# Reordering of the first blocks of the context projection, and wider score buffering for the last attention head

A Trainium2 kernel in raw Bass, reviewed for correctness before it was run.

## The reference

~~~python
import numpy as np
import jax
import jax.numpy as jnp
def _softmax(x, axis=-1):
    return jax.nn.softmax(x, axis=axis)
def _gelu(x):
    return jax.nn.gelu(x, approximate=True)
def _silu(x):
    return jax.nn.silu(x)
def _sigmoid(x):
    return jax.nn.sigmoid(x)
def _layernorm(x, axis=-1, eps=1e-05):
    m = jnp.mean(x, axis=axis, keepdims=True)
    v = jnp.var(x, axis=axis, keepdims=True)
    return (x - m) / jnp.sqrt(v + eps)
def _scatter_add(tgt, idx, src, axis=0):
    return tgt.at[idx].add(src)
def _segment_sum(src, seg, n):
    return jax.ops.segment_sum(src, seg, n)
kernel_name = 'mk_perceiver_d1_seqx_r2_c4324b'
def setup_inputs(seed: int=0):
    np.random.seed(seed)
    _w = jnp.asarray
    def _rec_inputs():
        import jax
        import jax.numpy as jnp
        _rk = jax.random.key(seed)
        x = -0.0002928 + 1 * jax.random.normal(jax.random.fold_in(_rk, 1), (1, 512, 512), jnp.float32)
        _lenS = 512 - jax.random.randint(jax.random.fold_in(_rk, 7), (1,), 0, max(1, 512 // 4) + 1, jnp.int32)
        _lenS2 = 8192 - jax.random.randint(jax.random.fold_in(_rk, 8), (1,), 0, max(1, 8192 // 4) + 1, jnp.int32)
        _ctx_1024P = jax.random.normal(jax.random.fold_in(_rk, 11), (1, 16, 512), jnp.float32)
        _ctx_1024c = jax.random.dirichlet(jax.random.fold_in(_rk, 511), 0.3 * jnp.ones((16,), jnp.float32), (1, 8192))
        _ctx_1024t = jnp.einsum('bsk,bkd->bsd', _ctx_1024c, _ctx_1024P)
        _ctx_1024t = _ctx_1024t * jax.lax.rsqrt(jnp.mean(jnp.square(_ctx_1024t)) + 1e-12) * 0.953939
        ctx_1024 = -1.39393e-06 + 0.999914 * (_ctx_1024t + 0.3 * jax.random.normal(jax.random.fold_in(_rk, 611), (1, 8192, 512), jnp.float32))
        return (x, ctx_1024)
    x, ctx_1024 = _rec_inputs()
    def _L0_xattn_setup():
        import jax, jax.numpy as jnp
        import numpy as np
        D_MODEL = 512
        NUM_HEADS = 16
        HEAD_DIM = D_MODEL // NUM_HEADS
        key = jax.random.key(seed)
        ks = jax.random.split(key, 11)
        B, S = (2, 1024)
        scale = 1.0 / np.sqrt(D_MODEL)
        inp = {'query': jax.random.normal(ks[0], (B, S, D_MODEL), jnp.float32), 'key': jax.random.normal(ks[1], (B, S, D_MODEL), jnp.float32), 'value': jax.random.normal(ks[2], (B, S, D_MODEL), jnp.float32), 'Wq': jax.random.normal(ks[3], (D_MODEL, D_MODEL), jnp.float32) * scale, 'bq': jnp.zeros((D_MODEL,), jnp.float32), 'Wk': jax.random.normal(ks[4], (D_MODEL, D_MODEL), jnp.float32) * scale, 'bk': jnp.zeros((D_MODEL,), jnp.float32), 'Wv': jax.random.normal(ks[5], (D_MODEL, D_MODEL), jnp.float32) * scale, 'bv': jnp.zeros((D_MODEL,), jnp.float32), 'Wo': jax.random.normal(ks[6], (D_MODEL, D_MODEL), jnp.float32) * scale, 'bo': jnp.zeros((D_MODEL,), jnp.float32)}
        return inp
    _L0_xattn_all = _L0_xattn_setup()
    _L0_xattn_in = {k: v for k, v in _L0_xattn_all.items() if k in ('Wq', 'bq', 'Wk', 'bk', 'Wv', 'bv', 'Wo', 'bo')}
    del _L0_xattn_all
    def _L0_attn_setup():
        import jax, jax.numpy as jnp
        import numpy as np
        NUM_HEADS = 16
        EMBED_DIM = 512
        def _linear_attention(x, Wq, bq, Wk, bk, Wv, bv, Wo, bo):
            B, S, D = x.shape
            H = NUM_HEADS
            hd = D // H
            v = (x @ Wv + bv).reshape(B, S, H, hd)
            q = (x @ Wq + bq).reshape(B, S, H, hd)
            k = (x @ Wk + bk).reshape(B, S, H, hd)
            q = jax.nn.elu(q) + 1.0
            k = jax.nn.elu(k) + 1.0
            qT = q.transpose(1, 0, 2, 3)
            kT = k.transpose(1, 0, 2, 3)
            vT = v.transpose(1, 0, 2, 3)
            s0 = jnp.zeros((B, H, hd, hd), dtype=x.dtype)
            z0 = jnp.zeros((B, H, hd), dtype=x.dtype)
            def step(carry, qkv):
                s, z = carry
                q_i, k_i, v_i = qkv
                s = s + jnp.einsum('bhd,bhm->bhdm', k_i, v_i)
                z = z + k_i
                qs = jnp.einsum('bhd,bhdm->bhm', q_i, s)
                qz = jnp.einsum('bhd,bhd->bh', q_i, z)[..., None]
                return ((s, z), qs / (qz + 1e-06))
            (_, _), values = jax.lax.scan(step, (s0, z0), (qT, kT, vT))
            values = values.transpose(1, 0, 2, 3).reshape(B, S, D)
            return values @ Wo + bo
        key = jax.random.key(seed)
        ks = jax.random.split(key, 6)
        B, S, D = (4, 1024, EMBED_DIM)
        sc = 1.0 / np.sqrt(D)
        return {'x': jax.random.normal(ks[0], (B, S, D), dtype=jnp.float32), 'mask': jnp.ones((B, S), dtype=jnp.int32), 'Wq': jax.random.normal(ks[1], (D, D), dtype=jnp.float32) * sc, 'bq': jnp.zeros((D,), dtype=jnp.float32), 'Wk': jax.random.normal(ks[2], (D, D), dtype=jnp.float32) * sc, 'bk': jnp.zeros((D,), dtype=jnp.float32), 'Wv': jax.random.normal(ks[3], (D, D), dtype=jnp.float32) * sc, 'bv': jnp.zeros((D,), dtype=jnp.float32), 'Wo': jax.random.normal(ks[4], (D, D), dtype=jnp.float32) * sc, 'bo': jnp.zeros((D,), dtype=jnp.float32)}
    _L0_attn_all = _L0_attn_setup()
    _L0_attn_in = {k: v for k, v in _L0_attn_all.items() if k in ('mask', 'Wq', 'bq', 'Wk', 'bk', 'Wv', 'bv', 'Wo', 'bo')}
    del _L0_attn_all
    def _L0_ffn_setup():
        import jax, jax.numpy as jnp
        import numpy as np
        TOP_K = 2
        EPS = 1e-10
        key = jax.random.key(seed)
        k1, k2, k3, k4 = jax.random.split(key, 4)
        B, S, H, E = (4, 1024, 512, 8)
        tokens = jax.random.normal(k1, (B, S, H), dtype=jnp.float32)
        router_w = jax.random.normal(k2, (E, H), dtype=jnp.float32) * (1.0 / np.sqrt(H))
        router_b = jax.random.normal(k3, (E,), dtype=jnp.float32) * 0.01
        expert_weights = jax.random.normal(k4, (E, H, H), dtype=jnp.float32) * (1.0 / np.sqrt(H))
        return {'tokens': tokens, 'router_w': router_w, 'router_b': router_b, 'expert_weights': expert_weights}
    _L0_ffn_all = _L0_ffn_setup()
    _L0_ffn_in = {k: v for k, v in _L0_ffn_all.items() if k in ('router_w', 'router_b', 'expert_weights')}
    del _L0_ffn_all
    return {'x': x, 'ctx_1024': ctx_1024, 'L0_xattn_Wq': _L0_xattn_in['Wq'], 'L0_xattn_bq': _L0_xattn_in['bq'], 'L0_xattn_Wk': _L0_xattn_in['Wk'], 'L0_xattn_bk': _L0_xattn_in['bk'], 'L0_xattn_Wv': _L0_xattn_in['Wv'], 'L0_xattn_bv': _L0_xattn_in['bv'], 'L0_xattn_Wo': _L0_xattn_in['Wo'], 'L0_xattn_bo': _L0_xattn_in['bo'], 'L0_attn_mask': _L0_attn_in['mask'], 'L0_attn_Wq': _L0_attn_in['Wq'], 'L0_attn_bq': _L0_attn_in['bq'], 'L0_attn_Wk': _L0_attn_in['Wk'], 'L0_attn_bk': _L0_attn_in['bk'], 'L0_attn_Wv': _L0_attn_in['Wv'], 'L0_attn_bv': _L0_attn_in['bv'], 'L0_attn_Wo': _L0_attn_in['Wo'], 'L0_attn_bo': _L0_attn_in['bo'], 'L0_ffn_router_w': _L0_ffn_in['router_w'], 'L0_ffn_router_b': _L0_ffn_in['router_b'], 'L0_ffn_expert_weights': _L0_ffn_in['expert_weights']}
def reference(x, ctx_1024, L0_xattn_Wq, L0_xattn_bq, L0_xattn_Wk, L0_xattn_bk, L0_xattn_Wv, L0_xattn_bv, L0_xattn_Wo, L0_xattn_bo, L0_attn_mask, L0_attn_Wq, L0_attn_bq, L0_attn_Wk, L0_attn_bk, L0_attn_Wv, L0_attn_bv, L0_attn_Wo, L0_attn_bo, L0_ffn_router_w, L0_ffn_router_b, L0_ffn_expert_weights):
    import jax
    import jax.numpy as jnp
    def _L0_xattn_ref(query, key, value, Wq, bq, Wk, bk, Wv, bv, Wo, bo):
        import jax, jax.numpy as jnp
        import numpy as np
        D_MODEL = 512
        NUM_HEADS = 16
        HEAD_DIM = D_MODEL // NUM_HEADS
        B, S, _ = query.shape
        q = query @ Wq + bq
        k = key @ Wk + bk
        v = value @ Wv + bv
        q = q.reshape(B, S, NUM_HEADS, HEAD_DIM).transpose(0, 2, 1, 3)
        k = k.reshape(B, -1, NUM_HEADS, HEAD_DIM).transpose(0, 2, 1, 3)
        v = v.reshape(B, -1, NUM_HEADS, HEAD_DIM).transpose(0, 2, 1, 3)
        scores = jnp.einsum('bhqd,bhkd->bhqk', q, k) / jnp.sqrt(jnp.asarray(HEAD_DIM, q.dtype))
        attn = jax.nn.softmax(scores, axis=-1)
        out = jnp.einsum('bhqk,bhkd->bhqd', attn, v)
        out = out.transpose(0, 2, 1, 3).reshape(B, S, D_MODEL)
        return out @ Wo + bo
    def _L0_attn_ref(x, mask, Wq, bq, Wk, bk, Wv, bv, Wo, bo):
        import jax, jax.numpy as jnp
        import numpy as np
        NUM_HEADS = 16
        EMBED_DIM = 512
        def _linear_attention(x, Wq, bq, Wk, bk, Wv, bv, Wo, bo):
            B, S, D = x.shape
            H = NUM_HEADS
            hd = D // H
            v = (x @ Wv + bv).reshape(B, S, H, hd)
            q = (x @ Wq + bq).reshape(B, S, H, hd)
            k = (x @ Wk + bk).reshape(B, S, H, hd)
            q = jax.nn.elu(q) + 1.0
            k = jax.nn.elu(k) + 1.0
            qT = q.transpose(1, 0, 2, 3)
            kT = k.transpose(1, 0, 2, 3)
            vT = v.transpose(1, 0, 2, 3)
            s0 = jnp.zeros((B, H, hd, hd), dtype=x.dtype)
            z0 = jnp.zeros((B, H, hd), dtype=x.dtype)
            def step(carry, qkv):
                s, z = carry
                q_i, k_i, v_i = qkv
                s = s + jnp.einsum('bhd,bhm->bhdm', k_i, v_i)
                z = z + k_i
                qs = jnp.einsum('bhd,bhdm->bhm', q_i, s)
                qz = jnp.einsum('bhd,bhd->bh', q_i, z)[..., None]
                return ((s, z), qs / (qz + 1e-06))
            (_, _), values = jax.lax.scan(step, (s0, z0), (qT, kT, vT))
            values = values.transpose(1, 0, 2, 3).reshape(B, S, D)
            return values @ Wo + bo
        return _linear_attention(x, Wq, bq, Wk, bk, Wv, bv, Wo, bo)
    def _L0_ffn_ref(tokens, router_w, router_b, expert_weights):
        import jax, jax.numpy as jnp
        import numpy as np
        TOP_K = 2
        EPS = 1e-10
        B, S, H = tokens.shape
        E = expert_weights.shape[0]
        logits = jnp.einsum('bsh,eh->bse', tokens, router_w) + router_b
        probs = jax.nn.softmax(logits, axis=-1)
        top_p, top_i = jax.lax.top_k(probs, TOP_K)
        w = top_p / (jnp.sum(top_p, axis=-1, keepdims=True) + EPS)
        x = tokens.reshape(-1, H)
        idx = top_i.reshape(-1, TOP_K)
        wf = w.reshape(-1, TOP_K)
        y_all = jnp.einsum('nh,ehd->ned', x, expert_weights)
        y_k = jnp.take_along_axis(y_all, idx[:, :, None], axis=1)
        out = jnp.einsum('nk,nkh->nh', wf, y_k)
        acc = jnp.clip(jnp.sum(wf, axis=-1), EPS, None)
        out = (out / acc[:, None]).reshape(B, S, H)
        scale = 1.0 + jnp.sum(w, axis=-1, keepdims=True) * EPS
        return out * scale
    x = x + _L0_xattn_ref(_layernorm(x, axis=-1), ctx_1024, ctx_1024, L0_xattn_Wq, L0_xattn_bq, L0_xattn_Wk, L0_xattn_bk, L0_xattn_Wv, L0_xattn_bv, L0_xattn_Wo, L0_xattn_bo)
    x = x + _L0_attn_ref(_layernorm(x, axis=-1), L0_attn_mask, L0_attn_Wq, L0_attn_bq, L0_attn_Wk, L0_attn_bk, L0_attn_Wv, L0_attn_bv, L0_attn_Wo, L0_attn_bo)
    x = x + _L0_ffn_ref(_layernorm(x, axis=-1), L0_ffn_router_w, L0_ffn_router_b, L0_ffn_expert_weights)
    return x
_drawn_inputs = setup_inputs
def setup_inputs(seed=0):
    import zlib
    import numpy as np
    out = dict(_drawn_inputs(seed))
    spreads = {'L0_xattn_bq': (0.0, 0.1),
     'L0_xattn_bk': (0.0, 0.8),
     'L0_xattn_bv': (0.0, 0.1),
     'L0_xattn_bo': (0.0, 0.1),
     'L0_attn_bq': (0.0, 0.8),
     'L0_attn_bk': (0.0, 0.8),
     'L0_attn_bv': (0.0, 0.1),
     'L0_attn_bo': (0.0, 0.1)}
    factors = {'L0_attn_Wq': 3.738}
    for name, (base, spread) in spreads.items():
        noise = np.random.default_rng([zlib.crc32(name.encode()), seed]).standard_normal(out[name].shape)
        drawn = base * np.exp(spread * noise) if base else spread * noise
        out[name] = jnp.asarray(drawn.astype(out[name].dtype))
    for name, factor in factors.items():
        out[name] = (out[name] * factor).astype(out[name].dtype)
    return out
~~~

## The kernel before

This version passed the check below.

Parts that the change does not touch are left out, as marked.

~~~python
import math
from contextlib import ExitStack
import numpy as np
import concourse.bass as bass
from concourse import mybir
F32 = mybir.dt.float32
F32R = mybir.dt.float32r
U32 = mybir.dt.uint32
ACT = mybir.ActivationFunctionType
ALU = mybir.AluOpType
AX = mybir.AxisListType
P = 128
S = 512
D = 512
C = D // P
KEYS = 8192
H = 16
HD = D // H
KB = 512
BLOCKS = KEYS // KB
KT = KEYS // P
EPS = 1e-5
QUADS = KT // 4
SLOTS = 32
AHEAD = 8
PV_LAG = 2
UNITS = C * (KEYS // 512)
PARTS = UNITS + 1
BANKS = 3
LOADS = 4
OWNER = "BABABABPBABBABAP"
LAST_OWNER = "BDAADAADAADAADAP"
# ... lines 33 to 50 left out
def project_context(nc, ins, scratch, ident, ones, selectors, stacks, maxima, room):
# ... lines 52 to 55 left out
    with ExitStack() as ctx:
        def sb(name, shape, dt=F32):
            return ctx.enter_context(nc.sbuf_tensor(name, shape, dt))
        def sem(name):
            return ctx.enter_context(nc.semaphore(name))
# ... lines 61 to 73 left out
        bank = [ctx.enter_context(nc.psum_tensor(f"proj{j}", [P, 512], F32)) for j in range(8)]
# ... lines 75 to 96 left out
        def w_v(name):
            return ins[name].rearrange("(c p) n -> p c n", p=P)
        block = ctx.enter_context(nc.Block())
        @block.sync
        def _(sp):
# ... lines 102 to 112 left out
            def store_keys(u, b):
                sp.wait_ge(khi_done, C * (b + 1))
                sp.wait_ge(klo_done, C * (b + 1))
                for h in range(2):
                    for k, part in enumerate((khi, klo, khi)):
                        sp.dma_start(keys[k * HD:(k + 1) * HD, h, bass.ds(b * KB, KB)].bitcast(F32),
                                     part[h * HD:(h + 1) * HD, u, 0, :].bitcast(F32)).then_inc(k_stacked[u], 16)
                sp.dma_start(khi_v[:, :, bass.ds(b * KB, KB)], khi[:, u].bitcast(F32)).then_inc(k_stored[u], 16)
# ... lines 121 to 130 left out
            def step(i, u, last):
                b = 2 * i + u
                store_keys(u, b)
                if not last:
                    load_ctx(b + 2)
                store_values(b)
            step(0, 0, False)
            sp.wait_ge(qhi_done, C)
            sp.wait_ge(qlo_done, C)
            for h in range(2):
                for q in (q1, q2):
                    for k, part in enumerate((qhi, qhi, qlo)):
                        sp.dma_start(q[k * HD:(k + 1) * HD, h, :].bitcast(F32),
# ... lines 144 to 158 left out
        def _(pool):
# ... lines 160 to 162 left out
            pool.affine_select(out=ident[:, :], in_=ident[:, :], compare_op=ALU.not_equal, fill=1.0,
                               base=0, pattern=[[-1, P]], channel_multiplier=1).then_inc(ident_done, 1)
            for h in range(2):
                pool.wait_ge(ident_done, 2 + h)
                pool.memset(keys[3 * HD:3 * HD + 1, h, :].bitcast(F32), 1.0).then_inc(ident_done, 1)
            pool.wait_ge(ident_done, 4)
            link = Chain(pool, consts)
            link(pool.memset(sel32[:, :], 0.0))
            for j in range(4):
                link(pool.affine_select(out=sel32[:, :], in_=sel32[:, :], compare_op=ALU.not_equal, fill=1.0,
                                        base=-HD * j, pattern=[[-1, HD]], channel_multiplier=1))
            link(pool.memset(spread[:, :, :], 0.0))
            sp_v = spread[:, :, :].rearrange("h c (l d) -> h c l d", d=HD)
            for j in range(4):
                link(pool.affine_select(out=sp_v, in_=sp_v, compare_op=ALU.not_equal, fill=1.0,
                                        base=-32 * j, pattern=[[-4, C], [-1, 4], [0, HD]], channel_multiplier=1))
        @block.scalar
        def _(act):
# ... lines 181 to 186 left out
            act.wait_ge(bias_in, 32)
            def keys_out(i, u, b, done):
                if isinstance(b, int) and b == 1:
                    act.wait_ge(q_stored, 32)
                    act.wait_ge(q_stacked, 16 * 12)
                elif not isinstance(b, int) or b > 1:
                    act.wait_ge(k_stored[u], 32 * i)
                    act.wait_ge(k_stacked[u], 96 * i)
                for g in range(C):
                    act.wait_ge(proj_done, done + g + 1)
                    act.activation(khi[:, u, g, :], bank[g][:, :], ACT.Identity, bias=bk[:, g:g + 1]).then_inc(khi_done, 1)
            def values_out(b, done, first):
                if not first:
                    act.wait_ge(v_stored, 16 * b)
                for t in range(2):
                    act.wait_ge(proj_done, done + t + 1)
                    act.activation(vout[:, :, t, :], bank[4 + t][:, :].rearrange("p (h d) -> p h d", d=HD),
                                   ACT.Copy).then_inc(va_done, 1)
            def split_next(b, u):
                act.wait_ge(ctx_in, 16 * (b + 1))
                act.activation(chi[:, 1 - u], craw[:, :, :], ACT.Copy).then_inc(chi_done, 1)
            def step(i, u, first, last):
                b = 2 * i + u
                keys_out(i, u, b, 8 * b)
                if not last:
                    split_next(b, u)
                values_out(b, 8 * b + 4, first)
            step(0, 0, True, False)
            act.wait_ge(var_ready, 1)
            act.activation(rstd[:, C:2 * C], rstd[:, 0:C], ACT.Sqrt).then_inc(std_ready, 1)
            act.wait_ge(xnT_psum, C)
            for c in range(C):
                act.activation(xs[:, c, :], bank[c][:, :], ACT.Copy).then_inc(xnT_ready, 1)
            for g in range(C):
                act.wait_ge(q_psum, g + 1)
                act.activation(qhi[:, g, :], bank[4 + g][:, :], ACT.Identity, bias=bq[:, g:g + 1]).then_inc(qhi_done, 1)
            split_next(1, 1)
            values_out(1, 8, False)
            keys_out(0, 1, 1, 10)
            with act.Fori(1, BLOCKS // 2 - 1) as i:
                for u in range(2):
                    step(i, u, False, False)
            for u in range(2):
                step(BLOCKS // 2 - 1, u, False, u == 1)
            act.wait_ge(turned, 1)
            act.activation(q2[3 * HD:3 * HD + 1, 0, :], bank[0][0:1, :], ACT.Copy, scale=-1.0).then_inc(turn_copied, 1)
        @block.vector
        def _(dve):
            link = Chain(dve, vec)
            for c in range(C):
                dve.wait_ge(first_hi, 2 * c + 2)
                dve.tensor_tensor(wlo[:, 0, c, :], wk_raw[:, c, :], whi[:, 0, c, :].bitcast(F32), ALU.subtract).then_inc(first_lo, 1)
                dve.tensor_tensor(clo[:, 0, c, :], craw[:, c, :], chi[:, 0, c, :].bitcast(F32), ALU.subtract).then_inc(first_lo, 1)
            dve.wait_ge(wv_hi, 1)
            dve.tensor_tensor(wlo[:, 1], wraw[:, :, :], whi[:, 1].bitcast(F32), ALU.subtract).then_inc(wv_lo, 1)
            dve.wait_ge(bias_in, 32)
            def maximum(b, t):
                n = C * b + t
                dve.wait_ge(p1_ready, n + 1)
                dve.tensor_reduce(parts[:, t, bass.ds(b, 1)], bank[6 + t % 2][:, :], AX.X, ALU.max).then_inc(part_done, 1)
            def keys_out(i, u, b):
                if isinstance(b, int) and b == 1:
                    dve.wait_ge(q_stored, 32)
                    dve.wait_ge(q_stacked, 16 * 12)
                elif not isinstance(b, int) or b > 1:
                    dve.wait_ge(k_stored[u], 32 * i)
                    dve.wait_ge(k_stacked[u], 96 * i)
                for g in range(C):
                    dve.wait_ge(khi_done, C * b + g + 1)
                    dve.scalar_tensor_tensor(klo[:, u, g, :], bank[g][:, :], bk[:, g:g + 1],
                                             khi[:, u, g, :].bitcast(F32), ALU.add, ALU.subtract).then_inc(klo_done, 1)
                    if not isinstance(b, int) or b > 0:
                        maximum(b - 1, g)
            def values_out(b, done, first):
                if not first:
                    dve.wait_ge(v_stored, 16 * b)
                for t in range(2, C):
                    dve.wait_ge(proj_done, done + t + 1)
                    dve.tensor_copy(vout[:, :, t, :], bank[2 + t][:, :].rearrange("p (h d) -> p h d", d=HD)).then_inc(vv_done, 1)
            def split_next(b, u):
                dve.wait_ge(chi_done, b + 1)
                dve.tensor_tensor(clo[:, 1 - u], craw[:, :, :], chi[:, 1 - u].bitcast(F32), ALU.subtract).then_inc(clo_done, 1)
            def step(i, u, last):
                b = 2 * i + u
                keys_out(i, u, b)
                if not last:
                    split_next(b, u)
                values_out(b, 8 * b + 4, False)
            keys_out(0, 0, 0)
            split_next(0, 0)
            dve.wait_ge(x_in, 16)
            norm_on_vector(dve, link, xs, xs, stats, mv, rstd, var_ready, std_ready, xn_ready, 1)
            values_out(0, 4, True)
            for g in range(C):
                dve.wait_ge(qhi_done, g + 1)
                dve.scalar_tensor_tensor(qlo[:, g, :], bank[4 + g][:, :], bq[:, g:g + 1],
                                         qhi[:, g, :].bitcast(F32), ALU.add, ALU.subtract).then_inc(qlo_done, 1)
            split_next(1, 1)
            keys_out(0, 1, 1)
            values_out(1, 12, False)
            with dve.Fori(1, BLOCKS // 2 - 1) as i:
                for u in range(2):
                    step(i, u, False)
            for u in range(2):
                step(BLOCKS // 2 - 1, u, u == 1)
            for t in range(C):
                maximum(BLOCKS - 1, t)
            dve.wait_ge(part_done, UNITS)
            dve.tensor_reduce(mx[:, :], parts[:, :, :], AX.X, ALU.max).then_inc(part_done, 1)
            dve.wait_ge(part_done, PARTS)
            for n in range(AHEAD):
                dve.wait_ge(p1_ready, UNITS + n + 1)
                dve.tensor_reduce(parts[:, n % C, n // C:n // C + 1], bank[6 + n % 2][:, :], AX.X, ALU.max).then_inc(part_done, 1)
        @block.tensor
        def _(pe):
            def unit(i, u, t, first):
                b = 2 * i + u
                n = C * b + t
                if t == 0:
                    pe.wait_ge(k_stacked[u], 96 * (i + 1))
                    if first:
                        pe.wait_ge(q_stacked, 16 * 12)
                if not (first and u == 0 and t < 2):
                    pe.wait_ge(part_done, n - 1)
                pe.matmul(bank[6 + t % 2][:, :], q1[0:3 * HD, 0, t * P:(t + 1) * P],
                          keys[0:3 * HD, 0, bass.ds(b * KB, KB)], start=True, stop=True).then_inc(p1_ready, 1)
            def key_products(u, g, c):
                for w, x, n in ((whi, chi, 0), (wlo, chi, 1), (whi, clo, 2)):
                    m = pe.matmul(bank[g][:, :], w[:, 0, c, g * P:(g + 1) * P], x[:, u, c, :],
                                  start=c == 0 and n == 0, stop=c == C - 1 and n == 2)
                return m
            def values(b, u, first, tiles=range(C)):
                for t in tiles:
                    if t >= 2:
                        pe.wait_ge(va_done, 2 * b + t - 1)
                    elif not first:
                        pe.wait_ge(vv_done, 2 * (b - 1) + t + 1)
                    for c in range(C):
                        for x, w, n in ((chi, whi, 0), (chi, wlo, 1), (clo, whi, 2)):
                            m = pe.matmul(bank[4 + t % 2][:, :], x[:, u, c, t * P:(t + 1) * P], w[:, 1, c, :],
                                          start=c == 0 and n == 0, stop=c == C - 1 and n == 2)
                    m.then_inc(proj_done, 1)
            for c in range(C):
                pe.wait_ge(first_lo, 2 * c + 2)
                for g in range(C):
                    m = key_products(0, g, c)
                    if c == C - 1:
                        m.then_inc(proj_done, 1)
            pe.wait_ge(wv_lo, 1)
            values(0, 0, True)
            pe.wait_ge(ident_done, 2)
            pe.wait_ge(xn_ready, C)
            for c in range(C):
                pe.wait_ge(klo_done, c + 1)
                for t in range(C):
                    m = pe.transpose(bank[c][:, t * P:(t + 1) * P], xs[:, t, c * P:(c + 1) * P], ident[:, :])
                m.then_inc(xnT_psum, 1)
            pe.wait_ge(xnT_ready, C)
            pe.wait_ge(wq_in, 16)
            pe.wait_ge(vv_done, 2)
            for g in range(C):
                for c in range(C):
                    m = pe.matmul(bank[4 + g][:, :], wraw[:, c, g * P:(g + 1) * P], xs[:, c, :], start=c == 0, stop=c == C - 1)
                m.then_inc(q_psum, 1)
            def step(i, u, first):
                b = 2 * i + u
                pe.wait_ge(chi_done, b)
                pe.wait_ge(clo_done, b)
                if first:
                    pe.wait_ge(qlo_done, C)
                    values(b, u, False, (0, 1))
                for g in range(C):
                    if not first:
                        pe.wait_ge(klo_done, C * (b - 1) + g + 1)
                    for c in range(C):
                        m = key_products(u, g, c)
                    m.then_inc(proj_done, 1)
                    unit(i if u else i - 1, 1 - u, g, first)
                values(b, u, False, (2, 3) if first else range(C))
            step(0, 1, True)
            with pe.Fori(1, BLOCKS // 2) as i:
                for u in range(2):
                    step(i, u, False)
            for t in range(C):
                unit(BLOCKS // 2 - 1, 1, t, False)
            for n in range(AHEAD):
                c, t = n // C, n % C
                pe.wait_ge(part_done, UNITS + n - 1 + (n >= 2))
                pe.matmul(bank[6 + n % 2][:, :], q1[0:3 * HD, 1, t * P:(t + 1) * P],
                          keys[0:3 * HD, 1, c * KB:(c + 1) * KB], start=True, stop=True).then_inc(p1_ready, 1)
                if n == 1:
                    pe.wait_ge(part_done, PARTS)
                    for t in range(C):
                        m = pe.matmul(bank[0][0:1, t * P:(t + 1) * P], mx[:, t:t + 1], ident[:, :], start=True, stop=True)
                    m.then_inc(turned, 1)
def owners(h):
    return LAST_OWNER if isinstance(h, int) and h == H - 1 else OWNER
def pool_quads(own):
    return [q for q in range(QUADS) if own[q] in "AB"]
def vec_tiles(own, q):
    return {"A": (2, 3), "D": (0, 1, 2, 3)}.get(own[q], ())
def pe_quads(own):
    return [q for q in range(QUADS) if own[q] == "P"]
def pool_adds(own, q=QUADS - 1):
    return sum(1 + (own[k] == "B") for k in pool_quads(own) if k <= q) - 1
def vec_adds(own, q=QUADS - 1):
    return sum(len(vec_tiles(own, k)) for k in range(q + 1)) - 1
def attend(nc, scratch, ident, ones, stacks, maxima, o_part, den_d):
    khi_d, klo_d, qhi_d, qlo_d, v_d = scratch
    keys, q1, q2 = stacks
    parts, mx, p1_ready, part_done, turned, turn_copied = maxima
    with ExitStack() as ctx:
        def sb(name, shape, dt=F32):
            return ctx.enter_context(nc.sbuf_tensor(name, shape, dt))
        def ps(name, shape):
            return ctx.enter_context(nc.psum_tensor(name, shape, F32))
        def sem(name):
            return ctx.enter_context(nc.semaphore(name))
        KS, KM = 3 * HD, 3 * HD + 1
        vh = sb("vh", [P, 2, KT, HD])
        prob = sb("prob", [P, SLOTS, S])
        pool_sum = sb("pool_sum", [P, 2, 2 * S])
        vec_sum = sb("vec_sum", [P, 2, S])
        den_sb = sb("den_sb", [P, 2, S])
        score = [ps(f"score{j}", [P, 512]) for j in range(BANKS)]
        pass1 = [ps(f"pass1{j}", [P, 512]) for j in range(BANKS)]
        out_ps = ps("out_ps", [P, 512])
        den_ps = ps("den_ps", [P, 512])
        keys_in = [[sem(f"keys_in{u}{c}") for c in range(LOADS)] for u in range(2)]
        q1_in, q2_in, v_in = ([sem(f"{n}_in{u}") for u in range(2)] for n in ("q1", "q2", "v"))
        score_ready, exp_done, pv_done = sem("score_ready"), sem("exp_done"), sem("pv_done")
        pool_added, vec_added = sem("pool_added"), sem("vec_added")
        den_done, o_evac, den_evac, den_stored = sem("den_done"), sem("o_evac"), sem("den_evac"), sem("den_stored")
        block = ctx.enter_context(nc.Block())
        @block.sync
        def _(sp):
            def rows(h):
                return bass.ds(h * HD, HD)
            def load_q(q, q_in, h, u):
                for k, src in enumerate((qhi_d, qhi_d, qlo_d)):
                    sp.dma_start(q[k * HD:(k + 1) * HD, u, :].bitcast(F32), src[rows(h), :]).then_inc(q_in[u], 16)
            def load_keys(h, u, c):
                n = KEYS // LOADS
                for k, src in enumerate((khi_d, klo_d, khi_d)):
                    sp.dma_start(keys[k * HD:(k + 1) * HD, u, c * n:(c + 1) * n].bitcast(F32),
                                 src[rows(h), c * n:(c + 1) * n]).then_inc(keys_in[u][c], 16)
            def load_v(h, u):
# ... lines 434 to 441 left out
            with sp.Fori(0, H // 2 - 1) as i:
                for u in range(2):
                    h = 2 * i + u
                    sp.wait_ge(p1_ready, UNITS * (h + 1))
                    load_q(q1, q1_in, h + 2, u)
                    for c in range(LOADS):
                        sp.wait_ge(score_ready, KT * h + (c + 1) * KT // LOADS)
                        load_keys(h + 2, u, c)
                    load_q(q2, q2_in, h + 2, u)
                    sp.wait_ge(pv_done, QUADS * (h + 1))
                    load_v(h + 2, u)
                    store_den(h, u)
            for h in (H - 2, H - 1):
                store_den(h, h % 2)
            sp.wait_ge(den_stored, 16 * H)
        def bank_of(u, n):
            return (n + u) % BANKS
        def free_at(u, n):
            return 1 if u == 0 and n < 2 else 2
        def units_beside(q):
            return [(1 + (4 * q + j + AHEAD) // UNITS, (4 * q + j + AHEAD) % UNITS) for j in range(4)]
        def first_pair(i):
            return isinstance(i, int) and i == 0
        @block.tensor
        def _(pe):
            def unit(i, u, h, base, n):
                c, t = n // C, n % C
                per = UNITS // LOADS
                if n % per == 0 and not first_pair(i):
                    pe.wait_ge(keys_in[u][n // per], 48 * i)
                if n == 0:
                    pe.wait_ge(q1_in[u], 48 * i)
                freed = n - free_at(u, n)
                pe.wait_ge(part_done, base + freed - (freed <= 0))
                if n == 2:
                    pe.wait_ge(turn_copied, h)
                pe.matmul(pass1[bank_of(u, n)][:, :], q1[0:KS, u, t * P:(t + 1) * P],
                          keys[0:KS, u, c * 512:(c + 1) * 512], start=True, stop=True).then_inc(p1_ready, 1)
            def turn(u, h):
                pe.wait_ge(part_done, PARTS * (h + 1))
                for t in range(C):
                    m = pe.matmul(pass1[bank_of(1 - u, 2)][0:1, t * P:(t + 1) * P], mx[:, t:t + 1], ident[:, :], start=True, stop=True)
                m.then_inc(turned, 1)
            def scores(i, u, h, base, k, first):
                if not (first and u == 0 and k < BANKS):
                    pe.wait_ge(exp_done, base + k - free_at(u, k))
                if k == 0:
                    if not first:
                        pe.wait_ge(q2_in[u], 48 * i)
                    pe.wait_ge(turn_copied, h + 1)
                pe.matmul(score[bank_of(u, k)][:, :], keys[0:KM, u, k * P:(k + 1) * P], q2[0:KM, u, :],
                          start=True, stop=True).then_inc(score_ready, 1)
            def values(i, u, h, q, first):
                if q == 0:
                    pe.wait_ge(v_in[u], 16 * (i + 1))
                    if not first:
                        pe.wait_ge(o_evac, h)
                own = owners(h)
                if q == pe_quads(own)[0] and not first:
                    pe.wait_ge(den_evac, h)
                if q in pe_quads(own):
                    for j in range(4):
                        pe.matmul(den_ps[j * HD:(j + 1) * HD, :], ones[:, 0:HD], prob[:, (4 * q + j) % SLOTS, :],
                                  start=q == pe_quads(own)[0], stop=j == 3 and q == pe_quads(own)[-1])
                for j in range(4):
                    m = pe.matmul(out_ps[j * HD:(j + 1) * HD, :], vh[:, u, 4 * q + j, :], prob[:, (4 * q + j) % SLOTS, :],
                                  start=q == 0, stop=q == QUADS - 1)
                m.then_inc(pv_done, 1)
                if q == QUADS - 1:
# ... lines 511 to 515 left out
            def pair(i, first, last):
                for u in range(2):
                    h = 2 * i + u
                    exps, parts_done = KT * h, [PARTS * (h + d) for d in (1, 2)]
                    for q in range(QUADS):
                        for j, (d, n) in enumerate(units_beside(q)):
                            scores(i, u, h, exps, 4 * q + j, first)
                            if not last or u + d < 2:
                                unit(i + (u + d) // 2, (u + d) % 2, h + d, parts_done[d - 1], n)
                            if n == 1 and not (last and u == 1):
                                turn((u + d - 1) % 2, h + d - 1)
                            if j != 1:
                                continue
                            if q >= PV_LAG:
                                values(i, u, h, q - PV_LAG, first and u == 0)
                            elif u == 1:
                                values(i, 0, h - 1, q + QUADS - PV_LAG, first)
                            elif not first:
                                values(i - 1, 1, h - 1, q + QUADS - PV_LAG, False)
            pair(0, True, False)
            with pe.Fori(1, H // 2 - 1) as i:
                pair(i, False, False)
            pair(H // 2 - 1, False, True)
            pe.wait_ge(exp_done, KT * H)
            for q in range(QUADS - PV_LAG, QUADS):
                values(H // 2 - 1, 1, H - 1, q, False)
        @block.vector
        def _(dve):
            def unit(u, h, base, n):
                dve.wait_ge(p1_ready, base + n + 1)
                if n == 0:
                    dve.wait_ge(part_done, PARTS * h)
                dve.tensor_reduce(parts[:, n % C, n // C:n // C + 1], pass1[bank_of(u, n)][:, :], AX.X, ALU.max).then_inc(part_done, 1)
                if n == UNITS - 1:
                    dve.wait_ge(part_done, PARTS * h + UNITS)
                    dve.wait_ge(turned, h)
                    dve.tensor_reduce(mx[:, :], parts[:, :, :], AX.X, ALU.max).then_inc(part_done, 1)
            def add(u, h, q, j, first):
                own = owners(h)
                mine = vec_tiles(own, q)
                if j not in mine:
                    return
                before = vec_adds(own, q) - len(mine) + mine.index(j)
                if before < 0:
                    return
                tile = prob[:, (4 * q + j) % SLOTS, :]
                dve.wait_ge(exp_done, KT * h + 4 * q + j + 1)
                if before == 0:
                    if not first:
                        dve.wait_ge(den_done, h - 1)
                    dve.tensor_tensor(vec_sum[:, u, :], prob[:, (4 * q + j - 1) % SLOTS, :], tile, ALU.add).then_inc(vec_added, 1)
                    return
                dve.wait_ge(vec_added, vec_adds(OWNER) * h + before)
                dve.tensor_tensor(vec_sum[:, u, :], tile, vec_sum[:, u, :], ALU.add).then_inc(vec_added, 1)
            def pair(i, first, last):
                for u in range(2):
                    h = 2 * i + u
                    ready = [UNITS * (h + d) for d in (1, 2)]
                    for q in range(QUADS):
                        for j, (d, n) in enumerate(units_beside(q)):
                            if not last or u + d < 2:
                                unit((u + d) % 2, h + d, ready[d - 1], n)
                            if q == 0:
                                continue
                            if owners(h)[q - 1] == "D":
                                add(u, h, q - 1, j, first)
                            elif j % 2:
                                add(u, h, q - 1, 2 + j // 2, first)
            pair(0, True, False)
# ... lines 585 to 588 left out
        def _(pool):
            def add(u, h, q, first):
                own = owners(h)
                two = prob[:, (4 * q) % SLOTS:(4 * q) % SLOTS + 4, :].rearrange("p (a b) n -> p a (b n)", a=2)
                if q == pool_quads(own)[0]:
                    pool.wait_ge(exp_done, KT * h + 4 * q + 4)
                    if not first:
                        pool.wait_ge(den_done, h - 1)
                    pool.tensor_tensor(pool_sum[:, u, :], two[:, 0], two[:, 1], ALU.add).then_inc(pool_added, 1)
                else:
                    pairs = 1 + (own[q] == "B")
                    for a in range(pairs):
                        pool.wait_ge(exp_done, KT * h + 4 * q + 2 * a + 2)
                        pool.wait_ge(pool_added, pool_adds(OWNER) * h + pool_adds(own, q) - pairs + a)
                        pool.tensor_tensor(pool_sum[:, u, :], two[:, a], pool_sum[:, u, :], ALU.add).then_inc(pool_added, 1)
# ... lines 604 to 611 left out
                for q in pool_quads(owners(h)):
                    add(h % 2, h, q, False)
        @block.scalar
        def _(act):
            def exponentials(u, h, q, js, first):
                for j in js:
                    k = 4 * q + j
                    if j == 0:
                        ago = SLOTS // 4
                        back, at = (0, q - ago) if q >= ago else (1, q - ago + QUADS)
                        if not (first and u == 0 and back):
                            act.wait_ge(pv_done, QUADS * (h - back) + at + 1)
                            own = owners(h - back)
                            if at in pool_quads(own):
                                act.wait_ge(pool_added, pool_adds(OWNER) * (h - back) + pool_adds(own, at))
                            if vec_tiles(own, at):
                                act.wait_ge(vec_added, vec_adds(OWNER) * (h - back) + vec_adds(own, at))
                    act.wait_ge(score_ready, KT * h + k + 1)
                    act.activation(prob[:, k % SLOTS, :], score[bank_of(u, k)][:, :], ACT.Exp, scale=1.0 / math.sqrt(HD)).then_inc(exp_done, 1)
            def copy_turn(u, h):
                act.wait_ge(turned, h + 1)
                act.activation(q2[KS:KM, u, :], pass1[bank_of(1 - u, 2)][0:1, 0:S], ACT.Copy, scale=-1.0).then_inc(turn_copied, 1)
            def evacuate(u, h, first):
                act.wait_ge(pv_done, QUADS * (h + 1))
                act.activation(o_part[:, bass.ds(h, 1), :].rearrange("p h n -> p (h n)"), out_ps[:, :], ACT.Copy).then_inc(o_evac, 1)
                act.wait_ge(den_done, h + 1)
                if not (first and h == 0):
                    act.wait_ge(den_stored, 16 * h)
                act.activation(den_sb[:, u, :], den_ps[:, :], ACT.Copy).then_inc(den_evac, 1)
            def pair(i, first, last):
                for u in range(2):
                    h = 2 * i + u
                    for q in range(QUADS):
                        exponentials(u, h, q, (0, 1), first)
                        d, n = units_beside(q)[1]
                        if n == 1 and not (last and u == 1):
                            copy_turn((u + d - 1) % 2, h + d - 1)
                        exponentials(u, h, q, (2, 3), first)
                        if q == PV_LAG - 1 and not (first and u == 0):
                            evacuate((u + 1) % 2, h - 1, first)
            pair(0, True, False)
# ... lines 653 to 656 left out
def finish(nc, ins, out, ident, ones, selectors, o_part, den_d):
    E = ins["experts"].shape[0]
    LINEAR_V, LINEAR_Q, LINEAR_K, LINEAR_O, EXPERTS = 1, 2, 3, 4, 5
    WEIGHTS = EXPERTS + E
    RING = 3
    with ExitStack() as ctx:
        def sb(name, shape, dt=F32):
            return ctx.enter_context(nc.sbuf_tensor(name, shape, dt))
        def sem(name):
            return ctx.enter_context(nc.semaphore(name))
# ... lines 667 to 692 left out
        BR = HD + 1
# ... lines 694 to 711 left out
        bank = [ctx.enter_context(nc.psum_tensor(f"fin{j}", [P, 512], F32)) for j in range(8)]
# ... lines 713 to 729 left out
        Y_BANKS = (4, 5, 0, 1, 2, 3, 6)
        CONSTS = 1 + 1 + 3 + 2 + 1
        block = ctx.enter_context(nc.Block())
        def chunks(a):
            return a.rearrange("(c p) n -> p c n", p=P)
        def tokens(t):
            return slice(t * P, (t + 1) * P)
        @block.sync
        def _(sp):
# ... lines 739 to 759 left out
        def _(pool):
# ... lines 761 to 769 left out
            link(pool.affine_select(out=d_v, in_=d_v, compare_op=ALU.is_ge, fill=0.0,
                                    base=0, pattern=[[0, 4], [-HD, 4], [0, HD]], channel_multiplier=1))
            link(pool.affine_select(out=d_v, in_=d_v, compare_op=ALU.is_ge, fill=0.0,
                                    base=HD - 1, pattern=[[0, 4], [HD, 4], [0, HD]], channel_multiplier=-1))
# ... lines 774 to 795 left out
        def _(pe):
            TERMS = ((0, 0), (0, 1), (1, 0))
# ... lines 798 to 905 left out
            def expert_tile(n):
                e, t = n // C, n % C
                w = EXPERTS + e
                pe.wait_ge(w_lo, w + 1)
                pe.wait_ge(xlo_ready, C + (t if e == 0 else C - 1) + 1)
                if n == 0:
                    pe.wait_ge(lin_out, C)
# ... lines 913 to 946 left out
        def _(act):
# ... lines 948 to 976 left out
            transposed(1, 1, 0)
            def values_out(t):
                act.wait_ge(v_ps, t + 1)
                act.activation(v[:, t, :], bank[4 + t][:, :], ACT.Copy).then_inc(v_ready, 1)
# ... lines 981 to 988 left out
            for n in range(2 * C):
# ... lines 990 to 992 left out
                act.wait_ge(neg_ready, n + 1)
                act.activation(tmp[:, n % 2, :], tmp[:, n % 2, :], ACT.Exp).then_inc(act_done, 1)
                act.activation((qT, kT)[k][:, g, :], bank[n][:, :], ACT.Relu, bias=cols[:, 1 + k, g:g + 1]).then_inc(elu_parts, 1)
            act.wait_ge(kk_ps, 1)
# ... lines 997 to 1192 left out
def perceiver(nc, ins, out):
    khi_d = nc.dram_tensor("keys_high", (D, KEYS), F32, kind="Internal").ap()
    klo_d = nc.dram_tensor("keys_low", (D, KEYS), F32, kind="Internal").ap()
    qhi_d = nc.dram_tensor("queries_high", (D, S), F32, kind="Internal").ap()
    qlo_d = nc.dram_tensor("queries_low", (D, S), F32, kind="Internal").ap()
    v_d = nc.dram_tensor("values", (H, P, BLOCKS, C * HD), F32, kind="Internal").ap()
    den_d = nc.dram_tensor("denominators", (4, H, S), F32, kind="Internal").ap()
    scratch = (khi_d, klo_d, qhi_d, qlo_d, v_d)
    with ExitStack() as ctx:
        ident = ctx.enter_context(nc.sbuf_tensor("ident", [P, P], F32))
        ones = ctx.enter_context(nc.sbuf_tensor("ones", [P, P], F32))
        selectors = (ctx.enter_context(nc.sbuf_tensor("sel32", [P, HD], F32)),
                     ctx.enter_context(nc.sbuf_tensor("spread", [P, C, P], F32)))
        o_part = ctx.enter_context(nc.sbuf_tensor("o_part", [P, H, S], F32))
        with ExitStack() as shared:
            keys = shared.enter_context(nc.sbuf_tensor("keys", [P, 2, KEYS], F32R))
            q1 = shared.enter_context(nc.sbuf_tensor("q1", [P, 2, S], F32R))
            q2 = shared.enter_context(nc.sbuf_tensor("q2", [P, 2, S], F32R))
            parts = shared.enter_context(nc.sbuf_tensor("parts", [P, C, UNITS // C], F32))
            mx = shared.enter_context(nc.sbuf_tensor("mx", [P, C], F32))
            maxima = (parts, mx) + tuple(shared.enter_context(nc.semaphore(n)) for n in ("p1_ready", "part_done", "turned", "turn_copied"))
# ... lines 1214 to 1216 left out
def kernel(**inputs):
# ... lines 1218 to 1234 left out
    ins = {k[3:]: nc.dram_tensor(k, v.shape, mybir.dt.from_np(v.dtype), kind="ExternalInput").ap() for k, v in arrays.items()}
    out = nc.dram_tensor("out", (S, D), F32, kind="ExternalOutput").ap()
# ... lines 1237 to 1240 left out
~~~

## The change

The change shortens two stretches where the tensor engine waits. In the projection, the query product runs chunk by chunk as each transposed slice of `xs` arrives. Value tile 2 of block 1 moves ahead of that block's key products, as soon as the first two query banks are free. In the last head no maximum pass is left to run, so its three PSUM banks join the score banks and the scores can run up to five tiles ahead of the exponentials.

~~~diff
--- before.py
+++ after.py
@@ -221,9 +221,9 @@
                 act.wait_ge(q_psum, g + 1)
                 act.activation(qhi[:, g, :], bank[4 + g][:, :], ACT.Identity, bias=bq[:, g:g + 1]).then_inc(qhi_done, 1)
             split_next(1, 1)
             values_out(1, 8, False)
-            keys_out(0, 1, 1, 10)
+            keys_out(0, 1, 1, 11)
             with act.Fori(1, BLOCKS // 2 - 1) as i:
                 for u in range(2):
                     step(i, u, False, False)
             for u in range(2):
@@ -256,12 +256,12 @@
                     dve.scalar_tensor_tensor(klo[:, u, g, :], bank[g][:, :], bk[:, g:g + 1],
                                              khi[:, u, g, :].bitcast(F32), ALU.add, ALU.subtract).then_inc(klo_done, 1)
                     if not isinstance(b, int) or b > 0:
                         maximum(b - 1, g)
-            def values_out(b, done, first):
+            def values_out(b, done, first, tiles=range(2, C)):
                 if not first:
                     dve.wait_ge(v_stored, 16 * b)
-                for t in range(2, C):
+                for t in tiles:
                     dve.wait_ge(proj_done, done + t + 1)
                     dve.tensor_copy(vout[:, :, t, :], bank[2 + t][:, :].rearrange("p (h d) -> p h d", d=HD)).then_inc(vv_done, 1)
             def split_next(b, u):
                 dve.wait_ge(chi_done, b + 1)
@@ -281,10 +281,11 @@
                 dve.wait_ge(qhi_done, g + 1)
                 dve.scalar_tensor_tensor(qlo[:, g, :], bank[4 + g][:, :], bq[:, g:g + 1],
                                          qhi[:, g, :].bitcast(F32), ALU.add, ALU.subtract).then_inc(qlo_done, 1)
             split_next(1, 1)
+            values_out(1, 8, False, (2,))
             keys_out(0, 1, 1)
-            values_out(1, 12, False)
+            values_out(1, 12, False, (3,))
             with dve.Fori(1, BLOCKS // 2 - 1) as i:
                 for u in range(2):
                     step(i, u, False)
             for u in range(2):
@@ -340,30 +341,32 @@
                 pe.wait_ge(klo_done, c + 1)
                 for t in range(C):
                     m = pe.transpose(bank[c][:, t * P:(t + 1) * P], xs[:, t, c * P:(c + 1) * P], ident[:, :])
                 m.then_inc(xnT_psum, 1)
-            pe.wait_ge(xnT_ready, C)
             pe.wait_ge(wq_in, 16)
             pe.wait_ge(vv_done, 2)
-            for g in range(C):
-                for c in range(C):
+            for c in range(C):
+                pe.wait_ge(xnT_ready, c + 1)
+                for g in range(C):
                     m = pe.matmul(bank[4 + g][:, :], wraw[:, c, g * P:(g + 1) * P], xs[:, c, :], start=c == 0, stop=c == C - 1)
-                m.then_inc(q_psum, 1)
+                    if c == C - 1:
+                        m.then_inc(q_psum, 1)
             def step(i, u, first):
                 b = 2 * i + u
                 pe.wait_ge(chi_done, b)
                 pe.wait_ge(clo_done, b)
                 if first:
+                    pe.wait_ge(qlo_done, 2)
+                    values(b, u, False, (0, 1, 2))
                     pe.wait_ge(qlo_done, C)
-                    values(b, u, False, (0, 1))
                 for g in range(C):
                     if not first:
                         pe.wait_ge(klo_done, C * (b - 1) + g + 1)
                     for c in range(C):
                         m = key_products(u, g, c)
                     m.then_inc(proj_done, 1)
                     unit(i if u else i - 1, 1 - u, g, first)
-                values(b, u, False, (2, 3) if first else range(C))
+                values(b, u, False, (3,) if first else range(C))
             step(0, 1, True)
             with pe.Fori(1, BLOCKS // 2) as i:
                 for u in range(2):
                     step(i, u, False)
@@ -457,8 +460,13 @@
         def bank_of(u, n):
             return (n + u) % BANKS
         def free_at(u, n):
             return 1 if u == 0 and n < 2 else 2
+        def is_last(h):
+            return isinstance(h, int) and h == H - 1
+        def score_bank(u, h, k):
+            n = (k + u) % (2 * BANKS)
+            return pass1[n - BANKS] if is_last(h) and n >= BANKS else score[bank_of(u, k)]
         def units_beside(q):
             return [(1 + (4 * q + j + AHEAD) // UNITS, (4 * q + j + AHEAD) % UNITS) for j in range(4)]
         def first_pair(i):
             return isinstance(i, int) and i == 0
@@ -482,15 +490,19 @@
                 for t in range(C):
                     m = pe.matmul(pass1[bank_of(1 - u, 2)][0:1, t * P:(t + 1) * P], mx[:, t:t + 1], ident[:, :], start=True, stop=True)
                 m.then_inc(turned, 1)
             def scores(i, u, h, base, k, first):
-                if not (first and u == 0 and k < BANKS):
+                if is_last(h):
+                    ago = 2 if k < 2 else 5
+                    if not 2 <= k < 5:
+                        pe.wait_ge(exp_done, base + k - ago)
+                elif not (first and u == 0 and k < BANKS):
                     pe.wait_ge(exp_done, base + k - free_at(u, k))
                 if k == 0:
                     if not first:
                         pe.wait_ge(q2_in[u], 48 * i)
                     pe.wait_ge(turn_copied, h + 1)
-                pe.matmul(score[bank_of(u, k)][:, :], keys[0:KM, u, k * P:(k + 1) * P], q2[0:KM, u, :],
+                pe.matmul(score_bank(u, h, k)[:, :], keys[0:KM, u, k * P:(k + 1) * P], q2[0:KM, u, :],
                           start=True, stop=True).then_inc(score_ready, 1)
             def values(i, u, h, q, first):
                 if q == 0:
                     pe.wait_ge(v_in[u], 16 * (i + 1))
@@ -626,9 +638,9 @@
                                 act.wait_ge(pool_added, pool_adds(OWNER) * (h - back) + pool_adds(own, at))
                             if vec_tiles(own, at):
                                 act.wait_ge(vec_added, vec_adds(OWNER) * (h - back) + vec_adds(own, at))
                     act.wait_ge(score_ready, KT * h + k + 1)
-                    act.activation(prob[:, k % SLOTS, :], score[bank_of(u, k)][:, :], ACT.Exp, scale=1.0 / math.sqrt(HD)).then_inc(exp_done, 1)
+                    act.activation(prob[:, k % SLOTS, :], score_bank(u, h, k)[:, :], ACT.Exp, scale=1.0 / math.sqrt(HD)).then_inc(exp_done, 1)
             def copy_turn(u, h):
                 act.wait_ge(turned, h + 1)
                 act.activation(q2[KS:KM, u, :], pass1[bank_of(1 - u, 2)][0:1, 0:S], ACT.Copy, scale=-1.0).then_inc(turn_copied, 1)
             def evacuate(u, h, first):
~~~

## The check

The check is the build for the chip, then a run in the instruction-level simulator with its race detector on. The run must end, and the outputs must be finite and agree with the reference within bounds. The ways it can end:

A. it passes
B. a data race: two accesses to the same memory (SBUF, PSUM or DRAM) that nothing orders, a PSUM bank conflict among them
C. a semaphore race: a wait that different increments can meet, or an increment or clear that is not ordered with a wait and can change what the wait sees
D. deadlock or hang: instructions wait on each other for ever, whether the build finds the cycle, the simulator stops, or the run times out
E. NaN or inf turns up in an output or on the way
F. wrong values: finite, but they differ from the reference by more than the check allows
G. a read of memory that was never written or still holds another tile's data, or an access out of bounds
H. the build refuses the kernel: no space, an operand or instruction that the hardware rules do not allow, or a check of the builder such as low-precision accumulation
I. the chip stops the program with an error

## The review, before the run

**`proj_done` counts.** The tensor engine adds 4 for the keys and 4 for the values of block 0, giving 8. Block 1 now gives values 0, 1, 2 = 9, 10, 11, keys = 12..15 and value 3 = 16.
- Scalar `values_out(1, 8, False)` waits 9 and 10, and `keys_out(0, 1, 1, 11)` waits 12..15.
- Vector tile 2 waits 8+2+1 = 11, and tile 3 waits 12+3+1 = 16.
- The total is still 16, so the loop offsets `8 * b` and `8 * b + 4` hold from b = 2.

**Banks 4 and 5 in block 1.**
- They last held query groups 0 and 1. `qlo` group g waits `qhi_done`, so `qlo_done` ≥ 2 covers both the scalar and the vector read.
- Tile 2 returns to bank 4 after `va_done` ≥ 2·1+2−1 = 3, which is the scalar copy of tile 0. Tile 3 waits for 4.
- In block 2, tile 0 waits `vv_done` ≥ 3, which is the early vector copy of tile 2.

**Banks 6 and 7.** They hold query groups 2 and 3 until `qlo_done` ≥ C. That wait still stands before the first `unit`.

**Query product.**
- The scalar engine waits `xnT_psum` ≥ C before it overwrites any part of `xs`, so no transpose still reads it.
- Each chunk waits `xnT_ready` ≥ c+1, and the slices are disjoint.
- The four open accumulation groups lie in four different banks, each started at c = 0. By the PSUM page of the Trainium skill, a start clears only its own bank, so the interleaving is sound.
- After c = 3 all four `xnT_ready` counts have been seen, so banks 0..3 are free for the block 1 keys.

**`vout` and cycles.** Vector tile 2 waits `v_stored` ≥ 16 before overwriting. That store belongs to block 0 and comes before the sync engine's query waits. Tile 2 on the tensor engine needs only the scalar copy of tile 0. The scalar engine reaches that copy before its `keys_out`. No cycle found.

**Last head, bank map.** Here u = 1. For k = 0, 1, 2, ... the banks are score1, score2, pass1[0], pass1[1], pass1[2], score0, then the same again with period 6. Both engines call `score_bank`. `is_last` is true only for the Python integer 15, never for a loop register.

**Last head, reuse.**
- Head 14 ended with k = 61, 62, 63 in score1, score2, score0. The needs are `exp_done` ≥ base−2 for k = 0, base−1 for k = 1 and base for k = 5. The code waits exactly these.
- From k = 6 the earlier user is k−6, whose exponential gives base+k−5, which is the wait.
- k = 2..4 have no exponential wait. Their banks were last read by the vector maxima of head 15 and by the scalar `copy_turn` in pass1[2]. `turn` waited `part_done` ≥ `PARTS * (h + 1)`, and k = 0 waits `turn_copied` ≥ 16.
- With `last` true and u = 1, no `unit` or `turn` runs on any engine in this head.

**Probability tiles, the least trusted place.** `values` has no `exp_done` wait of its own and lives on those in `scores`, which are now looser.
- At q = 0, k = 1 waits base−1. Quad 14 of head 14 needs base−4.
- At q = 1, k = 5 waits base. Quad 15 of head 14 needs all of head 14, which is base: exact.
- At q ≥ 2, k = 4q+1 waits base+4q−4. Quad q−2 ends at tile 4q−5 and needs base+4q−4: exact.
- Quads 14 and 15 of the last head follow `pe.wait_ge(exp_done, KT * H)`.
- Longer lookahead would break this; five does not.

**Deadlock in the last head.** `values(15, 0)` at k = 9 waits `o_evac` ≥ 15. The scalar engine evacuates after k = 7, whose scores are already issued. The evacuation needs quad 15 of head 14, issued at k = 5. Probability slots at quad q need values q−8, issued six quads earlier.

**Numerics, shapes, space.** Accumulation order per bank is unchanged. `pass1` tiles are `[P, 512]` F32 like `score`. No allocation is added.

The remaining doubt is in the omitted sync-engine lines, should one of them wait on an intermediate projection count.

Chances: A 89%, B 4%, C 1%, D 3%, E 0.5%, F 1.5%, G 0.5%, H 0.4%, I 0.1%.

Forecast: A.

## The result

The version passed the check.

## Which parts matter

Each of these was run through the same check:

- the change without its part at lines 344 to 357 (from `pe.wait_ge(xnT_ready, C)`) of the kernel before: failed with a data race ("PsumBankConflict: PSUM bank conflict (core 0): DVE READ(proj4) and the earlier Activation READ(proj4) both use PSUM bank 4, partitions 0-31, and nothing orders them: the earlier instruction is Activation instruction #27 and engine DVE is only synchronized with Activation instructions through #26. Two engines may not access one 2048-byte PSUM bank within the same 32-partition quadrant at the same time, reads included and whether or not their bytes overlap (here partitions 0-127 on Activation and 0-127 on DVE): the bank is one single-ported RAM per partiti")
- the change without its part at lines 492 to 630 (from `pe.matmul(score[bank_of(u, k)][:, :], keys[0:KM, u, k * P:(k + 1) * P]`) of the kernel before: failed with a data race ("PsumBankConflict: PSUM bank conflict (core 0): PE WRITE(score0) and the earlier Activation READ(score0) both use PSUM bank 0, partitions 0-31, and nothing orders them: the earlier instruction is Activation instruction #1133 and engine PE is only synchronized with Activation instructions through #1132. Two engines may not access one 2048-byte PSUM bank within the same 32-partition quadrant at the same time, reads included and whether or not their bytes overlap (here partitions 0-127 on Activation and 0-127 on PE): the bank is one single-ported RAM per par")

## Why

The change edits the streams of three engines at once. It holds because every moved producer took its waiters' counts along, and because the loosened waits of the last head came together with a new bank map. Two runs with a part left out show two of those ties directly.

**Value tile 2 of block 1 and `proj_done`.** Block 0 brings the count to 8. The tensor engine now issues `values(b, u, False, (0, 1, 2))`, giving 9, 10, 11. Four key groups give 12..15 and tile 3 gives 16. The scalar engine's `keys_out(0, 1, 1, 11)` waits 12..15. The vector engine's `values_out(1, 8, False, (2,))` waits 8 + 2 + 1 = 11, and its tile 3 waits 16.

**Bank 4 between the two readers.** Scalar tile 0 and vector tile 2 both read `bank[4]`, with no direct wait between them. The order runs through the tensor engine. Tile 2 first waits `pe.wait_ge(va_done, 2 * b + t - 1)`, which is 3 and so the scalar copy of tile 0. Its own increment is then the 11th that the vector engine waits for.

The first partial run breaks this chain. Lines 344 to 357 end at `values(b, u, False, (0, 1))`, so tile 2 is not issued there, while the final `(3,)` at line 365 stays. The 11th increment then comes from the first key group, which never waited on that scalar copy. The tool reports the result: "DVE READ(proj4) and the earlier Activation READ(proj4)" with nothing ordering them. Two reads suffice for a conflict.

**Query banks.** `pe.wait_ge(qlo_done, 2)` frees banks 4 and 5 for the early values. The wait for `C` still stands before the first `unit` writes bank 6. Weakening either wait was not run.

**Query product.** Each chunk waits `xnT_ready` ≥ c + 1. The four groups open together lie in four banks, and each bank still sums c = 0..3 in order. The first partial run also restored the old query order, but its failure says nothing about that order.

**Last head, waits and bank map together.** With u = 1, tiles k = 0.. use score1, score2, pass1[0], pass1[1], pass1[2], score0, with period 6. The waits are base−2 and base−1 for k = 0, 1, none for k = 2..4, base at k = 5, then base+k−5.

The second partial run keeps these waits but puts `score[bank_of(u, k)]` back on both engines. By that map k = 2 writes score0, since (2+1) % 3 = 0. Tile 63 of head 14 was the last in score0. At k = 1 the tensor engine had waited only base−1, which is through tile 62. The tool reports a tensor write to score0 against a scalar read, synchronised one instruction short (#1132 of #1133). In the full version score0 is first written at k = 5, which waits base.

**The `pass1` banks in the last head.** `turn` waits `part_done` ≥ `PARTS * (h + 1)`, after all maxima of head 15. Tile k = 0 waits `turn_copied` ≥ 16, after the scalar read of pass1[2]. With `last` and u = 1, no later `unit` or `turn` runs.

**Probability tiles.** `values` relies on the `exp_done` waits in `scores`. For q ≥ 2, tile 4q+1 waits base+4q−4, exactly what quad q−2 needs. The pass agrees with this. A deeper lookahead was not run.

The evidence does not settle whether either reordering saves time. It also does not test the vector-side and scalar-side edits in the projection one by one.

## On a chip

The PSUM page of the Trainium skill says colliding engines raise an error on the chip and can return wrong data. The pass supports the ordering, but no chip run is shown. Whether the waits on the tensor engine became shorter is also shown by nothing here.

## The review in hindsight

The forecast was right. Two steps decided it. One was the full count of `proj_done` through 8, 11, 15 and 16, joined with "Tile 2 returns to bank 4 after `va_done` ≥ 2·1+2−1 = 3". That is the chain whose loss the first partial run reports.

The other was the last-head table, which gave bank and wait for each k and noted that k = 5 needs base because tile 63 sat in score0. The second partial run breaks on that same tile in score0, which the old map reaches at k = 2, one instruction short.

The review could have stated outright that the scalar and vector reads of bank 4 are ordered only through the tensor engine's tile 2. It gave both links but in separate paragraphs.

It named the probability tiles as the least trusted place and worked out that the waits are exact from q = 1 on. No partial run above tests that place. Its remaining doubt, a sync-engine wait on an intermediate projection count, is answered by the pass.

## What to carry to other kernels

When a producer moves earlier under a counting semaphore, recount every waiter: the same number can be met by another increment that carries a different history. When waits are loosened because more banks are available, check waits and bank map as one table; here the loosened waits with the old map raced on the third tile. Two engines reading one PSUM bank in the same 32-partition quadrant need an order too, and it may run only through a third engine's wait.
